# Starting credits on the result, row-maximum, denominator and normalisation semaphores of the two-layer attention kernel, with their wait thresholds

A Trainium2 kernel in raw Bass, reviewed for correctness before it was run.

## The reference

~~~python
import numpy as np
import jax
import jax.numpy as jnp
def _softmax(x, axis=-1):
    return jax.nn.softmax(x, axis=axis)
def _gelu(x):
    return jax.nn.gelu(x, approximate=True)
def _silu(x):
    return jax.nn.silu(x)
def _sigmoid(x):
    return jax.nn.sigmoid(x)
def _layernorm(x, axis=-1, eps=1e-5):
    m = jnp.mean(x, axis=axis, keepdims=True)
    v = jnp.var(x, axis=axis, keepdims=True)
    return (x - m) / jnp.sqrt(v + eps)
def _scatter_add(tgt, idx, src, axis=0):
    return tgt.at[idx].add(src)
def _segment_sum(src, seg, n):
    return jax.ops.segment_sum(src, seg, n)
kernel_name = 'mk_conv_seq_d2_conv_nchw64_778ff8'
def setup_inputs(seed: int = 0):
    np.random.seed(seed)
    _w = jnp.asarray
    def _rec_inputs():
        import jax
        import jax.numpy as jnp
        _gk = jax.random.key(seed)
        x = -0.0009438 + 1 * jax.random.normal(jax.random.fold_in(_gk, 1), (2, 64, 96, 96), jnp.float32)
        return x
    x = _rec_inputs()
    def _L0_conv_setup():
        import jax, jax.numpy as jnp
        import numpy as np
        B, C, IC, H, W = (2, 64, 32, 96, 96)
        key = jax.random.key(seed)
        ks = jax.random.split(key, 8)
        s_in = 1.0 / np.sqrt(C)
        s_ic = 1.0 / np.sqrt(IC)
        return {'x': jax.random.normal(ks[0], (B, C, H, W), dtype=jnp.float32), 'Wg': jax.random.uniform(ks[1], (IC, C), jnp.float32, -s_in, s_in), 'bg': jax.random.uniform(ks[2], (IC,), jnp.float32, -s_in, s_in), 'Wt': jax.random.uniform(ks[3], (IC, C), jnp.float32, -s_in, s_in), 'bt': jax.random.uniform(ks[4], (IC,), jnp.float32, -s_in, s_in), 'Wp': jax.random.uniform(ks[5], (IC, C), jnp.float32, -s_in, s_in), 'bp': jax.random.uniform(ks[6], (IC,), jnp.float32, -s_in, s_in), 'Wo': jax.random.uniform(ks[7], (C, IC), jnp.float32, -s_ic, s_ic), 'bo': jax.random.uniform(jax.random.fold_in(key, 9), (C,), jnp.float32, -s_ic, s_ic)}
    _L0_conv_all = _L0_conv_setup()
    _L0_conv_in = {k: v for k, v in _L0_conv_all.items() if k in ('Wg', 'bg', 'Wt', 'bt', 'Wp', 'bp', 'Wo', 'bo', )}
    del _L0_conv_all
    def _L1_conv_setup():
        import jax, jax.numpy as jnp
        import numpy as np
        key = jax.random.key(seed)
        ks = jax.random.split(key, 7)
        B, C, H, W = (4, 64, 64, 64)
        C8 = C // 8
        return {'x': jax.random.normal(ks[0], (B, C, H, W), dtype=jnp.float32), 'Wq': jax.random.normal(ks[1], (C8, C), dtype=jnp.float32) * 0.05, 'bq': jax.random.normal(ks[2], (C8,), dtype=jnp.float32) * 0.05, 'Wk': jax.random.normal(ks[3], (C8, C), dtype=jnp.float32) * 0.05, 'bk': jax.random.normal(ks[4], (C8,), dtype=jnp.float32) * 0.05, 'Wv': jax.random.normal(ks[5], (C, C), dtype=jnp.float32) * 0.05, 'bv': jax.random.normal(ks[6], (C,), dtype=jnp.float32) * 0.05}
    _L1_conv_all = _L1_conv_setup()
    _L1_conv_in = {k: v for k, v in _L1_conv_all.items() if k in ('Wq', 'bq', 'Wk', 'bk', 'Wv', 'bv', )}
    del _L1_conv_all
    return {
        "x": x,
        "L0_conv_Wg": _L0_conv_in["Wg"],
        "L0_conv_bg": _L0_conv_in["bg"],
        "L0_conv_Wt": _L0_conv_in["Wt"],
        "L0_conv_bt": _L0_conv_in["bt"],
        "L0_conv_Wp": _L0_conv_in["Wp"],
        "L0_conv_bp": _L0_conv_in["bp"],
        "L0_conv_Wo": _L0_conv_in["Wo"],
        "L0_conv_bo": _L0_conv_in["bo"],
        "L1_conv_Wq": _L1_conv_in["Wq"],
        "L1_conv_bq": _L1_conv_in["bq"],
        "L1_conv_Wk": _L1_conv_in["Wk"],
        "L1_conv_bk": _L1_conv_in["bk"],
        "L1_conv_Wv": _L1_conv_in["Wv"],
        "L1_conv_bv": _L1_conv_in["bv"],
    }
def reference(x, L0_conv_Wg, L0_conv_bg, L0_conv_Wt, L0_conv_bt, L0_conv_Wp, L0_conv_bp, L0_conv_Wo, L0_conv_bo, L1_conv_Wq, L1_conv_bq, L1_conv_Wk, L1_conv_bk, L1_conv_Wv, L1_conv_bv):
    import jax
    import jax.numpy as jnp
    def _L0_conv_ref(x, Wg, bg, Wt, bt, Wp, bp, Wo, bo):
        import jax, jax.numpy as jnp
        import numpy as np
        B, C, IC, H, W = (2, 64, 32, 96, 96)
        b, c, h, w = x.shape
        n = h * w
        xf = x.reshape(b, c, n)
        def proj(Wc, bc):
            return jnp.einsum('bcn,oc->bon', xf, Wc) + bc[None, :, None]
        g = proj(Wg, bg)
        theta = proj(Wt, bt)
        phi = proj(Wp, bp)
        scores = jnp.einsum('bcn,bcm->bnm', theta, phi)
        att = jax.nn.softmax(scores, axis=-1)
        y = jnp.einsum('bnm,bcm->bcn', att, g)
        o = jnp.einsum('bcn,oc->bon', y, Wo) + bo[None, :, None]
        return o.reshape(b, c, h, w) + x
    def _L1_conv_ref(x, Wq, bq, Wk, bk, Wv, bv):
        import jax, jax.numpy as jnp
        import numpy as np
        B, C, H, W = x.shape
        N = H * W
        xf = x.reshape(B, C, N)
        q = jnp.einsum('dc,bcn->bnd', Wq, xf) + bq
        k = jnp.einsum('dc,bcn->bdn', Wk, xf) + bk[:, None]
        v = jnp.einsum('dc,bcn->bdn', Wv, xf) + bv[:, None]
        attn = jnp.einsum('bnd,bdm->bnm', q, k)
        attn = jax.nn.softmax(attn, axis=-2)
        out = jnp.einsum('bcm,bnm->bcn', v, attn)
        return out.reshape(B, C, H, W) + x
    def _gn(v, G=32, eps=1e-5):
        B_, C_, H_, W_ = v.shape
        g = v.reshape(B_, G, C_ // G, H_, W_)
        m = jnp.mean(g, axis=(2, 3, 4), keepdims=True)
        s = jnp.var(g, axis=(2, 3, 4), keepdims=True)
        return ((g - m) / jnp.sqrt(s + eps)).reshape(v.shape)
    def _ln_c(v, eps=1e-6):
        m = jnp.mean(v, axis=1, keepdims=True)
        s = jnp.var(v, axis=1, keepdims=True)
        return (v - m) / jnp.sqrt(s + eps)
    def _ln_t(v, eps=1e-5):
        m = jnp.mean(v, axis=-1, keepdims=True)
        s = jnp.var(v, axis=-1, keepdims=True)
        return (v - m) / jnp.sqrt(s + eps)
    def _to_tokens(v):
        B_, C_, H_, W_ = v.shape
        return v.reshape(B_, C_, H_ * W_).transpose(0, 2, 1)
    def _from_tokens(t, like):
        B_, C_, H_, W_ = like.shape
        return t.transpose(0, 2, 1).reshape(B_, C_, H_, W_)
    x = _L0_conv_ref(x, L0_conv_Wg, L0_conv_bg, L0_conv_Wt, L0_conv_bt, L0_conv_Wp, L0_conv_bp, L0_conv_Wo, L0_conv_bo)
    x = _L1_conv_ref(x, L1_conv_Wq, L1_conv_bq, L1_conv_Wk, L1_conv_bk, L1_conv_Wv, L1_conv_bv)
    return x
_drawn_inputs = setup_inputs
def setup_inputs(seed=0):
    import zlib
    import numpy as np
    out = dict(_drawn_inputs(seed))
    spreads = {}
    factors = {'L0_conv_bt': 4.802, 'L0_conv_bp': 8.0, 'L1_conv_bq': 8.0, 'L1_conv_bk': 8.0}
    for name, (base, spread) in spreads.items():
        noise = np.random.default_rng([zlib.crc32(name.encode()), seed]).standard_normal(out[name].shape)
        drawn = base * np.exp(spread * noise) if base else spread * noise
        out[name] = jnp.asarray(drawn.astype(out[name].dtype))
    for name, factor in factors.items():
        out[name] = (out[name] * factor).astype(out[name].dtype)
    return out
~~~

## The kernel before

This version passed the check below.

Parts that the change does not touch are left out, as marked.

~~~python
from contextlib import ExitStack
import concourse.bass as bass
from concourse import mybir
F32 = mybir.dt.float32
F32R = mybir.dt.float32r
ALU = mybir.AluOpType
ACT = mybir.ActivationFunctionType
AX = mybir.AxisListType
BANK = 512
D = 32
P3 = 3 * D
K = 128
W_T, W_P, W_Q, W_K = 0, 2 * P3, 4 * P3, 6 * P3
W_G = 8 * P3
W_V = W_G + 2 * D
W_O = W_V + 2 * 64
W_BG = W_O + 4 * 64
W_BV = W_BG + D
W_BT = W_BV + 64
W_BP, W_BQ, W_BK, W_BO = W_BT + 1, W_BT + 2, W_BT + 3, W_BT + 4
W_COLS = W_BT + 5
def attention_kernel(nc, x, wpack, out):
    B, C, N = x.shape
    H = N // 2
    T = N // 128
    TH = T // 2
    CH = H // BANK
    assert C == 64 and H % BANK == 0 and N % 128 == 0
    PARTS = 3
    PW = H // PARTS
    AW = 384
    AU = H // (2 * AW)
    A_SLOTS = 4
    UW = 3 * BANK
    THIRDS = 3
    THW = N // THIRDS
    assert THW == 2 * UW
    QW = UW // 4
    QD = 352
    B_SLOTS = 4
    PAIRS = T // 2
    JW = 2 * BANK
    NJ = N // JW
    FILLS = CH
    STEPS = 2 * NJ
    assert STEPS == 2 * FILLS and STEPS % 3 == 0
    LAG = 3
    def chunk_of(c, f):
        return (c * CH + f) // 2, (c * CH + f) % 2
    LAST_FILL = [max(f for c in range(2) for f in range(FILLS) if chunk_of(c, f)[0] == j) for j in range(NJ)]
    BY_USE = sorted(range(NJ), key=lambda j: LAST_FILL[j])
    SHARED = BY_USE[:4]
    ORDER = [(0, j) for j in BY_USE] + [(1, j) for j in BY_USE[4:] + SHARED]
    assert all(2 * LAST_FILL[j] + 1 + LAG < STEPS - len(SHARED) for j in SHARED)
    BY_DVE = (1, 5)
    ctx = ExitStack()
    with ctx:
        def sb(name, shape, dt=F32, stack=ctx):
            return stack.enter_context(nc.sbuf_tensor(name, shape, dt))
        def sem(name):
            return ctx.enter_context(nc.semaphore(name))
# ... lines 62 to 71 left out
        with ExitStack() as l0:
# ... lines 73 to 86 left out
            with ExitStack() as pass_b:
                p0 = sb("p0", [128, 4, UW], F32, pass_b)
                psum_p = sb("psum_p", [128, 2, 4, QD], F32, pass_b)
                z_sb = sb("z_sb", [128, 2, QW], F32, pass_b)
                yn = sb("yn", [128, 2 * THIRDS, QW], F32, pass_b)
        with ExitStack() as l1:
            qst = sb("qst", [K, N], F32R, l1)
# ... lines 94 to 103 left out
        kst_d = nc.dram_tensor("kst_d", [P3, N], F32, kind="Internal").ap()
        vT_d = nc.dram_tensor("vT_d", [128, T * 64], F32, kind="Internal").ap()
        ps = ctx.enter_context(nc.psum_tensor("ps", [128, 8, BANK], F32))
        w_in, x_in = sem("w_in"), [sem(f"x_in{k}") for k in range(PARTS)]
        waited = sem("waited")
        id_zero, const_done = sem("id_zero"), sem("const_done")
# ... lines 110 to 112 left out
        d_mm, s_mm, s_abs, s_max = sem("d_mm"), sem("s_mm"), sem("s_abs"), sem("s_max")
        nm_tile, nm_step, nm_t, nm_copied, nm_in = sem("nm_tile"), sem("nm_step"), sem("nm_t"), sem("nm_copied"), sem("nm_in")
        slot_in = [sem(f"slot_in{s}") for s in range(B_SLOTS)]
        st_mm, p_exp, p_summed, p_used = sem("st_mm"), sem("p_exp"), sem("p_summed"), sem("p_used")
        rest_zero, ones_set, q_zero, o_zero, y_copied, z_mm, z_copied, z_inv, y_done = sem("rest_zero"), sem("ones_set"), sem("q_zero"), sem("o_zero"), sem("y_copied"), sem("z_mm"), sem("z_copied"), sem("z_inv"), sem("y_done")
        wo_mm, x1_done = sem("wo_mm"), sem("x1_done")
        kv_out = sem("kv_out")
# ... lines 120 to 123 left out
        fill_mm, fill_copied, fill_dve, fill_pool = sem("fill_mm"), sem("fill_copied"), sem("fill_dve"), sem("fill_pool")
        result_out = [sem(f"result_out{k}") for k in range(PARTS)]
        GT, VT = 6, 4
        jobs0 = ([("theta", h, c) for c in range(CH) for h in range(2)]
# ... lines 128 to 133 left out
        K_JOBS = len(jobs0) + 2 * CH
        V_JOBS = K_JOBS + TH // VT
        JOBS = len(jobs0) + len(jobs1)
        HI_JOBS = sum(n not in "gv" for n, _, _ in jobs0 + jobs1)
# ... lines 138 to 140 left out
            "q": (qst, W_Q, 1, W_BQ), "k": (kst, W_K, 2, W_BK),
        }
        def split_target(name, h, c):
            if name in ("sum", "diff"):
                return psd[0:P3, int(name == "diff"), c * BANK:(c + 1) * BANK], 2, W_BP if name == "sum" else None
            dst, _, lo, bias = stacks[name]
            return dst[0:P3, h * H + c * BANK:h * H + (c + 1) * BANK], lo, bias
        A_CREDIT = 3
        B_CREDIT = 2 * B_SLOTS
        A_UNITS, B_UNITS = T * AU, THIRDS * T * 2
        def unit(k):
            return ps[:, 3 * (k % 2):3 * (k % 2) + 3, :]
        def half_fills(s, main, tail):
            if s < LAG:
                return [(2, STEPS - LAG + s)] if tail else []
            return [(1, s - LAG)] if main else []
        FLUSH = [(2, k) for k in range(STEPS - LAG, STEPS)] + [(1, k) for k in range(STEPS)]
        ACT_FILLS = [f for f in range(FILLS) if f not in BY_DVE]
        def chunk_scores(s):
            return ps[:, 2 * (s % 3):2 * (s % 3) + 2, :]
        def fill_bank(parity, f):
            return 6 + (parity + f) % 2
        def evac_slot(parity, f):
            return (parity * len(ACT_FILLS) + ACT_FILLS.index(f)) % 2
        NM, SS, EE, WW, ES, MIN, SUM, INV = 0, 10, 20, 30, 40, 50, 51, 52
        def pair_steps(eng, step):
            step(0, 0, False, False)
            step(1, 1, True, False)
            with eng.Fori(0, PAIRS // 2 - 1) as i:
                for parity in range(2):
                    step(i * 2 + (2 + parity), parity, True, True)
        def apart(eng):
            eng.sem_inc(waited, 1)
        block = ctx.enter_context(nc.Block())
        @block.sync
        def _(sp):
            def copy_words(to, of):
                return sp.dma_start(to.bitcast(F32), of.bitcast(F32))
            sp.dma_start(w[:, :], wpack).then_inc(w_in, 16)
            sp.sem_inc(p_used, B_CREDIT)
            with sp.Fori(0, B) as b:
                for k in range(PARTS):
                    sp.wait_ge(result_out[k], b * 32)
                    for h in range(2):
                        sp.dma_start(x_sb[64 * h:64 * h + 64, k * PW:(k + 1) * PW],
                                     x[bass.ds(b, 1), :, h * H + k * PW:h * H + (k + 1) * PW]
                                     .rearrange("a c n -> (a c) n")).then_inc(x_in[k], 16)
                def load_theta(s, tile):
                    copy_words(thslot[0:P3, s, :], th[0:P3, bass.ds(tile * 128, 128)]).then_inc(th_in[s], 16)
                sp.wait_ge(proj_lo, b * JOBS + len(jobs0))
                for s in range(A_SLOTS):
                    load_theta(s, s)
                with sp.Fori(0, T // A_SLOTS - 1) as i:
                    for s in range(A_SLOTS):
                        sp.wait_ge(s_mm, b * A_UNITS + i * (A_SLOTS * AU) + (s + 1) * AU)
                        load_theta(s, i * A_SLOTS + (A_SLOTS + s))
                sp.wait_ge(ones_set, b + 1)
                sp.wait_ge(nm_copied, b + 1)
                for r in range(2):
                    copy_words(th[P3 + r:P3 + r + 1, :].rearrange("a (t n) -> a t n", n=128), nmT[:, r, :]).then_inc(nm_in, 16)
                with sp.Fori(0, THIRDS) as third:
                    with sp.Fori(0, T // B_SLOTS) as i:
                        for s in range(B_SLOTS):
                            sp.wait_ge(p_used, b * B_UNITS + third * (2 * T) + i * (2 * B_SLOTS) + 2 * (s + 1))
                            copy_words(phslot[:, s, :], ph[:, bass.ds(i * (B_SLOTS * 128) + s * 128, 128)])\
                                .then_inc(slot_in[s], 16)
                            sp.dma_start(gslot[:, s, :], gT[:, bass.ds(i * (B_SLOTS * D) + s * D, D)])\
                                .then_inc(slot_in[s], 16)
                sp.wait_ge(proj_lo, b * JOBS + K_JOBS)
                for s in range(2):
                    copy_words(kslot[0:P3, s, :], kst[:, s * 256:(s + 1) * 256]).then_inc(k_in[s], 16)
                sp.dma_start(kst_d, kst[:, :].bitcast(F32)).then_inc(kv_out, 16)
                sp.wait_ge(proj_lo, b * JOBS + V_JOBS)
                for s in range(2):
                    sp.dma_start(vslot[:, s, :], vT[:, s * 128:(s + 1) * 128]).then_inc(v_in[s], 16)
                sp.dma_start(vT_d, vT[:, :]).then_inc(kv_out, 16)
                sp.wait_ge(kv_out, b * 32 + 32)
                apart(sp)
                def load_kv(s, pair):
                    sp.dma_start(kslot[0:P3, s, :].bitcast(F32), kst_d[:, bass.ds(pair * 256, 256)]).then_inc(k_in[s], 16)
                    sp.dma_start(vslot[:, s, :], vT_d[:, bass.ds(pair * 128, 128)]).then_inc(v_in[s], 16)
                with sp.Fori(0, PAIRS // 2 - 1) as i:
                    for s in range(2):
                        sp.wait_ge(vw_done, b * T + i * 4 + 2 * (s + 1))
                        load_kv(s, i * 2 + (2 + s))
                for k in range(PARTS):
                    done = (k + 1) * FILLS // PARTS
                    last = (PAIRS - 1, [f for f in BY_DVE if f < done], [f for f in ACT_FILLS if f < done])
                    sp.wait_ge(fill_dve, b * (PAIRS * len(BY_DVE)) + last[0] * len(BY_DVE) + len(last[1]))
                    apart(sp)
                    sp.wait_ge(fill_pool, b * (PAIRS * len(ACT_FILLS)) + last[0] * len(ACT_FILLS) + len(last[2]))
                    for h in range(2):
                        sp.dma_start(out[bass.ds(b, 1), :, h * H + k * PW:h * H + (k + 1) * PW]
                                     .rearrange("a c n -> (a c) n"),
                                     x_sb[64 * h:64 * h + 64, k * PW:(k + 1) * PW]).then_inc(result_out[k], 16)
            for k in range(PARTS):
                sp.wait_ge(result_out[k], B * 32)
        @block.tensor
        def _(pe):
            def project(b, jobs, base):
                for k, (name, h, c) in enumerate(jobs):
                    if k >= 8:
                        pe.wait_ge(proj_lo, b * JOBS + (base + k - 7))
                    if base == 0 and k % (2 * CH // PARTS) == 0 and k < 2 * CH:
                        pe.wait_ge(x_in[k // (2 * CH // PARTS)], b * 32 + 32)
                    o = ps[:, k % 8, :]
                    if name in ("sum", "diff"):
                        mm = nc.tensor.matmul(o[0:P3, :], w_half[:, int(name == "diff"), :],
                                              x_sb[:, c * BANK:(c + 1) * BANK], start=True, stop=True)
                    elif name in stacks:
                        col = stacks[name][1]
                        mm = nc.tensor.matmul(o[0:P3, :], w[:, col + h * P3:col + (h + 1) * P3],
                                              x_sb[:, c * BANK:(c + 1) * BANK], start=True, stop=True)
                    else:
                        col, wide, tiles = (W_G, 2 * D, GT) if name == "g" else (W_V, 2 * 64, VT)
                        for t in range(tiles):
                            mm = nc.tensor.matmul(o[:, t * wide:(t + 1) * wide],
                                                  x_sb[:, (c + t) * 128:(c + t + 1) * 128],
                                                  w[:, col:col + wide], start=True, stop=True)
                    mm.then_inc(proj_mm, 1)
            pe.sem_inc(s_max, A_CREDIT)
            pe.sem_inc(s_abs, A_CREDIT)
            pe.wait_ge(w_half_done, 4)
            pe.wait_ge(const_done, 3)
            with pe.Fori(0, B) as b:
                project(b, jobs0, 0)
                pe.wait_ge(proj_lo, b * JOBS + len(jobs0))
                pe.wait_ge(rest_zero, b * 4 + 4)
                apart(pe)
                with pe.Fori(0, T // A_SLOTS) as i:
                    for s in range(A_SLOTS):
                        pe.wait_ge(th_in[s], b * (16 * T // A_SLOTS) + i * 16 + 16)
                        at = b * A_UNITS + i * (A_SLOTS * AU) + s * AU
                        def half_unit(k, u):
                            for half in range(2):
                                col = (2 * u + half) * AW
                                mm = nc.tensor.matmul(ps[:, 4 * (u % 2) + 2 * k + half, 0:AW], thslot[:, s, :],
                                                      psd[:, k, col:col + AW], start=True, stop=True)
                            mm.then_inc(d_mm if k else s_mm, 1)
                        for u in range(AU + 1):
                            if u < AU:
                                pe.wait_ge(s_abs, at + (u + A_CREDIT - 1))
                                half_unit(1, u)
                            if u >= 1:
                                pe.wait_ge(s_max, at + (u - 1 + A_CREDIT - 1))
                                half_unit(0, u - 1)
                pe.wait_ge(nm_step, b * 2 + 2)
                nc.tensor.transpose(ps[0:T, 0, 0:128], nmh[:, :].bitcast(F32), ident[:, :])
                nc.tensor.transpose(ps[0:T, 0, 128:256], nml[:, :], ident[:, :]).then_inc(nm_t, 1)
                pe.wait_ge(nm_copied, b + 1)
                pe.wait_ge(nm_in, b * 32 + 32)
                pe.wait_ge(ones_set, b + 1)
                apart(pe)
                with pe.Fori(0, THIRDS) as third:
                    def scores(i, k):
                        if k % 2 == 0:
                            pe.wait_ge(slot_in[k // 2 % B_SLOTS],
                                       b * (32 * THIRDS * T // B_SLOTS) + third * (32 * T // B_SLOTS) + i * 32
                                       + 32 * (k // (2 * B_SLOTS) + 1))
                        for c in range(3):
                            mm = nc.tensor.matmul(unit(k)[:, c, :], phslot[:, k // 2 % B_SLOTS, :],
                                                  th[:, bass.ds(third * THW + (k % 2 * UW + c * BANK), BANK)],
                                                  start=True, stop=True)
                        mm.then_inc(st_mm, 1)
                    def products(k):
                        for g in range(4):
                            nc.tensor.matmul(ps[D * g:D * g + D, 6 + k % 2, 0:QW],
                                             gslot[:, k // 2, :], p0[:, k % 4, g * QW:(g + 1) * QW],
                                             start=False, stop=False, skip_group_check=True)
                        for g in range(4):
                            mm = nc.tensor.matmul(ps[D * g:D * g + D, 6 + k % 2, QW:2 * QW - QD],
                                                  ones[:, :], p0[:, k % 4, g * QW + QD:(g + 1) * QW],
                                                  start=False, stop=False, skip_group_check=True)
                        mm.then_inc(p_used, 1)
                    def tiles(i, last):
                        for k in range(2 * B_SLOTS):
                            pe.wait_ge(p_exp, b * B_UNITS + third * (2 * T) + i * (2 * B_SLOTS) + (k + 1))
                            if not last or k + 2 < 2 * B_SLOTS:
                                scores(i, k + 2)
                            products(k)
                    scores(0, 0)
                    scores(0, 1)
                    pe.wait_ge(o_zero, b * (THIRDS + 1) + third + 1)
                    apart(pe)
                    with pe.Fori(0, T // B_SLOTS - 1) as i:
                        tiles(i, False)
                    tiles(T // B_SLOTS - 1, True)
                    pe.wait_ge(p_summed, b * B_UNITS + third * (2 * T) + (2 * T + B_CREDIT))
                    pe.wait_ge(y_copied, b * (2 * THIRDS) + third * 2 + 2)
                    for u in range(2):
                        for g in range(4):
                            mm = nc.tensor.matmul(ps[D * g:D * g + D, 6 + u, 0:QD], ones[:, :],
                                                  psum_p[:, u, g, :], start=True, stop=True)
                    mm.then_inc(z_mm, 1)
                pe.wait_ge(z_copied, b * THIRDS + THIRDS)
                pe.wait_ge(o_zero, b * (THIRDS + 1) + THIRDS + 1)
                for k in range(H // QW):
                    if k < 8 and k % 4 == 0:
                        pe.wait_ge(y_done, b * THIRDS + (THIRDS - 1 + k // 4))
                    if k >= 8:
                        pe.wait_ge(x1_done, b * (H // QW) + (k - 7))
                    for h in range(2):
                        mm = nc.tensor.matmul(ps[64 * h:64 * h + 64, k % 8, 0:QW],
                                              w[:, W_O + 64 * (k % 4):W_O + 64 * (k % 4 + 1)],
                                              yn[:, THIRDS * h + k // 4, :], start=True, stop=True)
                    mm.then_inc(wo_mm, 1)
                pe.wait_ge(x1_done, b * (H // QW) + H // QW)
                project(b, jobs1, len(jobs0))
                pe.wait_ge(proj_lo, b * JOBS + JOBS)
                pe.wait_ge(q_zero, b + 1)
                def half_fill(pair, parity, hf, early):
                    f, tile = hf // 2, hf % 2
                    bank = fill_bank(parity, f)
                    if hf < 2:
                        pe.wait_ge(vw_done, b * T + pair * 2 + (tile + 1))
                    if tile == 0 and not (early and f < 2):
                        back, g = (0, f - 2) if f >= 2 else (1, f + FILLS - 2)
                        mine, by = (BY_DVE, fill_dve) if g in BY_DVE else (ACT_FILLS, fill_copied)
                        pe.wait_ge(by, b * (PAIRS * len(mine)) + pair * len(mine)
                                   + (mine.index(g) + 1 - back * len(mine)))
                    for c in range(2):
                        j, part = chunk_of(c, f)
                        mm = nc.tensor.matmul(ps[64 * c:64 * c + 64, bank, :], vw[:, 2 * parity + tile, j, :],
                                              p1[:, p1_slot(parity, tile, j), part * BANK:(part + 1) * BANK],
                                              start=(tile == 0), stop=(tile == 1))
                    if tile == 1:
                        mm.then_inc(fill_mm, 1)
                def step(pair, parity, main, tail):
                    for s in range(STEPS):
                        if s == 0:
                            pe.wait_ge(k_in[parity], b * (8 * PAIRS) + (pair - parity) * 8 + 16)
                        if s >= 3 or main:
                            pe.wait_ge(t_exp, b * (PAIRS * STEPS) + pair * STEPS + (s - 2))
                        tile, j = ORDER[s]
                        for c in range(2):
                            at = j * JW + c * BANK
                            mm = nc.tensor.matmul(chunk_scores(s)[:, c, :],
                                                  kslot[:, parity, tile * 128:(tile + 1) * 128],
                                                  qst[:, at:at + BANK], start=True, stop=True)
# ... lines 380 to 383 left out
                for back, hf in FLUSH:
                    half_fill(PAIRS - back, (PAIRS - back) % 2, hf, False)
                pe.wait_ge(fill_copied, b * (PAIRS * len(ACT_FILLS)) + PAIRS * len(ACT_FILLS))
                pe.wait_ge(fill_dve, b * (PAIRS * len(BY_DVE)) + PAIRS * len(BY_DVE))
        @block.scalar
        def _(act):
            def project_hi(b, jobs, base):
                for k, (name, h, c) in enumerate(jobs):
                    if name in "gv":
                        continue
                    dst, _, bias = split_target(name, h, c)
                    act.wait_ge(proj_mm, b * JOBS + (base + k + 1))
                    if bias is None:
                        ins = nc.scalar.activation(dst, ps[0:P3, k % 8, :], ACT.Copy)
                    else:
                        ins = nc.scalar.activation(dst, ps[0:P3, k % 8, :], ACT.Identity,
                                                   bias=w[0:P3, bias:bias + 1])
                    ins.then_inc(proj_hi, 1)
            act.wait_ge(w_in, 16)
            with act.Fori(0, B) as b:
                project_hi(b, jobs0, 0)
                with act.Fori(0, T // 2) as i:
                    for u in range(2 * AU):
                        act.wait_ge(d_mm, b * A_UNITS + i * (2 * AU) + (u + 1))
                        act.wait_ge(s_max, b * A_UNITS + i * (2 * AU) + (u + A_CREDIT - 2))
                        at = 4 * (u % 2) + 2
                        nc.scalar.activation(absd[:, u % 3], ps[:, at:at + 2, 0:AW], ACT.Abs).then_inc(s_abs, 1)
                act.wait_ge(nm_t, b + 1)
                nc.scalar.activation(nmT[:, :, :], ps[0:T, 0, 0:256].rearrange("p (r n) -> p r n", r=2), ACT.Copy)\
                    .then_inc(nm_copied, 1)
                with act.Fori(0, THIRDS) as third:
                    with act.Fori(0, T // 2) as i:
                        for k in range(4):
                            at = b * B_UNITS + third * (2 * T) + i * 4 + k
                            act.wait_ge(st_mm, at + 1)
                            act.wait_ge(p_used, at + (1 + B_CREDIT - 4))
                            act.wait_ge(p_summed, at + (1 + B_CREDIT - 4))
                            nc.scalar.activation(p0[:, k, :], unit(k).rearrange("p a n -> p (a n)"), ACT.Exp)\
                                .then_inc(p_exp, 1)
                    act.wait_ge(p_used, b * B_UNITS + third * (2 * T) + (2 * T + B_CREDIT))
                    act.wait_ge(y_done, b * THIRDS + third)
                    nc.scalar.activation(yn[:, bass.ds(third * 2, 2), :], ps[:, 6:8, 0:QW], ACT.Copy)\
                        .then_inc(y_copied, 1)
                    nc.scalar.activation(z_sb[:, :, QD:QW], ps[:, 6:8, QW:2 * QW - QD], ACT.Copy).then_inc(y_copied, 1)
                    act.wait_ge(z_mm, b * THIRDS + third + 1)
                    nc.scalar.activation(z_sb[:, :, 0:QD], ps[:, 6:8, 0:QD], ACT.Copy).then_inc(z_copied, 1)
                project_hi(b, jobs1, len(jobs0))
                act.wait_ge(kv_out, b * 32 + 32)
                for s in range(2):
                    act.wait_ge(k_in[s], b * (8 * PAIRS) + 16)
                    act.wait_ge(v_in[s], b * (8 * PAIRS) + 16)
                def copy_fill(pair, parity, f, early):
                    e = evac_slot(parity, f)
                    n = ACT_FILLS.index(f)
                    act.wait_ge(fill_mm, b * (PAIRS * FILLS) + pair * FILLS + (f + 1))
                    if not (early and n < 2):
                        act.wait_ge(fill_pool, b * (PAIRS * len(ACT_FILLS)) + pair * len(ACT_FILLS) + (n - 1))
                    nc.scalar.activation(evac[:, e, :], ps[:, fill_bank(parity, f), :], ACT.Copy)\
                        .then_inc(fill_copied, 1)
                def step(pair, parity, main, tail):
                    for s in range(STEPS):
                        tile, j = ORDER[s]
                        act.wait_ge(t_max, b * (PAIRS * STEPS) + pair * STEPS + (s + 1))
                        shared = tile == 1 and j in SHARED
                        if main if shared else tail:
                            act.wait_ge(fill_mm, b * (PAIRS * FILLS) + pair * FILLS
                                        + (LAST_FILL[j] + 1 - (1 if shared else 2) * FILLS))
                        st = stat[:, tile, :]
                        nc.scalar.activation(p1[:, p1_slot(parity, tile, j), :],
                                             chunk_scores(s).rearrange("p a n -> p (a n)"),
                                             ACT.Exp, bias=st[:, NM + j:NM + j + 1],
                                             accum_out=st[:, SS + j:SS + j + 1]).then_inc(t_exp, 1)
                        if s % NJ == NJ - 1:
                            act.wait_ge(m_min, b * T + pair * 2 + (tile + 1))
                            nc.scalar.activation(st[:, EE:EE + NJ], st[:, NM:NM + NJ], ACT.Exp,
                                                 bias=st[:, MIN:MIN + 1], scale=-1.0).then_inc(m_exp, 1)
                        for back, hf in half_fills(s, main, tail):
                            if hf % 2 and hf // 2 in ACT_FILLS:
                                copy_fill(pair - back, (parity + back) % 2, hf // 2, back == 1 and not tail)
                pair_steps(act, step)
                for back, hf in FLUSH:
                    if hf % 2 and hf // 2 in ACT_FILLS:
                        copy_fill(PAIRS - back, (PAIRS - back) % 2, hf // 2, False)
        @block.vector
        def _(dve):
            def project_lo(b, jobs, base, hi_base):
                his = 0
                for k, (name, h, c) in enumerate(jobs):
                    if name in "gv":
                        bias, wide, dst, n = (W_BG, D, gT, GT) if name == "g" else (W_BV, 64, vT, VT)
                        dve.wait_ge(proj_mm, b * JOBS + (base + k + 1))
                        nc.vector.tensor_tensor(
                            dst[:, :].rearrange("p (h t d) -> p h t d", h=2, d=wide)[:, :, c:c + n, :],
                            ps[:, k % 8, 0:2 * n * wide].rearrange("p (t h d) -> p h t d", h=2, d=wide),
                            w[:, bias:bias + wide].unsqueeze(1).unsqueeze(1).broadcast_to((128, 2, n, wide)),
                            ALU.add).then_inc(proj_lo, 1)
                        continue
                    his += 1
                    dst, lo, bias = split_target(name, h, c)
                    r = slice(D * lo, D * lo + D)
                    dve.wait_ge(proj_hi, b * HI_JOBS + (hi_base + his))
                    if bias is None:
                        ins = nc.vector.tensor_tensor(dst[r, :], ps[r, k % 8, :], dst[r, :].bitcast(F32), ALU.subtract)
                    else:
                        ins = nc.vector.scalar_tensor_tensor(
                            out=dst[r, :], in0=ps[r, k % 8, :], scalar=w[r, bias:bias + 1],
                            in1=dst[r, :].bitcast(F32), op0=ALU.add, op1=ALU.subtract)
                    ins.then_inc(proj_lo, 1)
            dve.sem_inc(p_summed, B_CREDIT)
            dve.wait_ge(w_in, 16)
            for h in range(2):
                r = slice(64 * h, 64 * h + 64)
                wp = w[r, W_P + h * P3:W_P + (h + 1) * P3]
                for k in range(2):
                    nc.vector.tensor_scalar(w_half[r, k, :], wp, -0.5 if h and k else 0.5, None, ALU.mult)\
                        .then_inc(w_half_done, 1)
            with dve.Fori(0, B) as b:
                project_lo(b, jobs0, 0, 0)
                with dve.Fori(0, T // 4) as i:
                    for u in range(4 * AU):
                        if u == 0:
                            dve.wait_ge(nm_tile, b * (T // 4) + i)
                        dve.wait_ge(s_mm, b * A_UNITS + i * (4 * AU) + (u + 1))
                        dve.wait_ge(s_abs, b * A_UNITS + i * (4 * AU) + (u + 1 + A_CREDIT))
                        apart(dve)
                        at = 4 * (u % 2)
                        nc.vector.tensor_tensor_reduce(
                            out=absd[:, u % 3], in0=ps[:, at:at + 2, 0:AW], in1=absd[:, u % 3], scale=1.0,
                            scalar=-3.0e38, op0=ALU.add, op1=ALU.max,
                            accum_out=part[:, u // AU, u % AU:u % AU + 1]).then_inc(s_max, 1)
                    dve.wait_ge(s_max, b * A_UNITS + i * (4 * AU) + (4 * AU + A_CREDIT))
                    nc.vector.tensor_reduce(negmax[:, bass.ds(i * 4, 4)], part[:, :, :], AX.X, ALU.max, negate=True)\
                        .then_inc(nm_tile, 1)
                dve.wait_ge(nm_tile, b * (T // 4) + T // 4)
                nc.vector.tensor_copy(nmh[:, :], negmax[:, :]).then_inc(nm_step, 1)
                dve.wait_ge(nm_step, b * 2 + 1)
                nc.vector.tensor_tensor(nml[:, :], negmax[:, :], nmh[:, :].bitcast(F32), ALU.subtract)\
                    .then_inc(nm_step, 1)
                nc.vector.memset(ps[:, 6:8, 0:2 * QW - QD], 0.0).then_inc(o_zero, 1)
                with dve.Fori(0, THIRDS) as third:
                    def sums(i, first):
                        for k in range(4):
                            dve.wait_ge(p_exp, b * B_UNITS + third * (2 * T) + i * 4 + (k + 1))
                            mine = p0[:, k, :].rearrange("p (g q) -> p g q", g=4)[:, :, 0:QD]
                            if first and k < 2:
                                if k == 0:
                                    dve.wait_ge(z_mm, b * THIRDS + third)
                                nc.vector.tensor_copy(psum_p[:, k], mine).then_inc(p_summed, 1)
                                continue
                            dve.wait_ge(p_summed, b * B_UNITS + third * (2 * T) + i * 4 + (k - 1 + B_CREDIT))
                            nc.vector.tensor_tensor(psum_p[:, k % 2], mine, psum_p[:, k % 2], ALU.add)\
                                .then_inc(p_summed, 1)
                    sums(0, True)
                    apart(dve)
                    with dve.Fori(0, T // 2 - 1) as i:
                        sums(i + 1, False)
                    dve.wait_ge(z_copied, b * THIRDS + third + 1)
                    apart(dve)
                    nc.vector.memset(ps[:, 6:8, 0:2 * QW - QD], 0.0).then_inc(o_zero, 1)
                    dve.wait_ge(y_copied, b * (2 * THIRDS) + third * 2 + 2)
                    nc.vector.reciprocal(z_sb[:, :, :], z_sb[:, :, :]).then_inc(z_inv, 1)
                    dve.wait_ge(z_inv, b * THIRDS + third + 1)
                    y = yn[:, bass.ds(third * 2, 2), :]
                    nc.vector.tensor_tensor(y, y, z_sb[:, :, :], ALU.mult).then_inc(y_done, 1)
                    apart(dve)
                for k in range(H // QW):
                    dve.wait_ge(wo_mm, b * (H // QW) + (k + 1))
                    xs = x_sb[:, k * QW:(k + 1) * QW]
                    nc.vector.scalar_tensor_tensor(out=xs, in0=ps[:, k % 8, 0:QW], scalar=w[:, W_BO:W_BO + 1],
                                                   in1=xs, op0=ALU.add, op1=ALU.add).then_inc(x1_done, 1)
                project_lo(b, jobs1, len(jobs0), HI_JOBS0)
                FIRST = BY_DVE[0]
                def add_fill(pair, parity, f, first):
                    dve.wait_ge(fill_mm, b * (PAIRS * FILLS) + pair * FILLS + (f + 1))
                    n = BY_DVE.index(f)
                    if not first:
                        dve.wait_ge(fill_dve, b * (PAIRS * len(BY_DVE)) + pair * len(BY_DVE) + n)
                    xs = x_sb[:, f * BANK:(f + 1) * BANK]
                    nc.vector.tensor_tensor(xs, ps[:, fill_bank(parity, f), :], xs, ALU.add).then_inc(fill_dve, 1)
                def factors(pair, tile, early):
                    st = stat[:, tile, :]
                    dve.wait_ge(m_exp, b * T + pair * 2 + (tile + 1))
                    nc.vector.tensor_tensor_reduce(out=st[:, ES:ES + NJ], in0=st[:, EE:EE + NJ], in1=st[:, SS:SS + NJ],
                                                   scale=1.0, scalar=0.0, op0=ALU.mult, op1=ALU.add,
                                                   accum_out=st[:, SUM:SUM + 1]).then_inc(m_sum, 1)
                    dve.wait_ge(m_sum, b * T + pair * 2 + (tile + 1))
                    nc.vector.reciprocal(st[:, INV:INV + 1], st[:, SUM:SUM + 1]).then_inc(m_inv, 1)
# ... lines 571 to 600 left out
        def _(pool):
# ... lines 602 to 609 left out
            with pool.Fori(0, B) as b:
# ... lines 611 to 620 left out
                FIRST = ACT_FILLS[0]
# ... lines 622 to 676 left out
def kernel(**inputs):
# ... lines 678 to 681 left out
    B, C, HH, WWD = a["x"].shape
# ... lines 683 to 688 left out
    aps = [nc.dram_tensor(n, v.shape, mybir.dt.from_np(v.dtype), kind="ExternalInput").ap() for n, v in arrays.items()]
    out = nc.dram_tensor("out", (B, C, HH * WWD), F32, kind="ExternalOutput").ap()
# ... lines 691 to 694 left out
~~~

## The change

The kernel orders buffer reuse across batches, thirds and tiles with counting semaphores, and several of these waits had a threshold of zero on their first trip. This version gives `result_out`, `nm_tile`, `z_mm` and `y_done` a starting credit, as `s_max`, `s_abs`, `p_used` and `p_summed` already have. Every wait on the four is raised by the same credit, so the first trip waits for a real increment and later trips mean what they meant before. No data movement or arithmetic changes.

~~~diff
--- before.py
+++ after.py
@@ -177,11 +177,13 @@
             def copy_words(to, of):
                 return sp.dma_start(to.bitcast(F32), of.bitcast(F32))
             sp.dma_start(w[:, :], wpack).then_inc(w_in, 16)
             sp.sem_inc(p_used, B_CREDIT)
+            for k in range(PARTS):
+                sp.sem_inc(result_out[k], 32)
             with sp.Fori(0, B) as b:
                 for k in range(PARTS):
-                    sp.wait_ge(result_out[k], b * 32)
+                    sp.wait_ge(result_out[k], b * 32 + 32)
                     for h in range(2):
                         sp.dma_start(x_sb[64 * h:64 * h + 64, k * PW:(k + 1) * PW],
                                      x[bass.ds(b, 1), :, h * H + k * PW:h * H + (k + 1) * PW]
                                      .rearrange("a c n -> (a c) n")).then_inc(x_in[k], 16)
@@ -233,9 +235,9 @@
                         sp.dma_start(out[bass.ds(b, 1), :, h * H + k * PW:h * H + (k + 1) * PW]
                                      .rearrange("a c n -> (a c) n"),
                                      x_sb[64 * h:64 * h + 64, k * PW:(k + 1) * PW]).then_inc(result_out[k], 16)
             for k in range(PARTS):
-                sp.wait_ge(result_out[k], B * 32)
+                sp.wait_ge(result_out[k], B * 32 + 32)
         @block.tensor
         def _(pe):
             def project(b, jobs, base):
                 for k, (name, h, c) in enumerate(jobs):
@@ -259,8 +261,9 @@
                                                   w[:, col:col + wide], start=True, stop=True)
                     mm.then_inc(proj_mm, 1)
             pe.sem_inc(s_max, A_CREDIT)
             pe.sem_inc(s_abs, A_CREDIT)
+            pe.sem_inc(z_mm, 1)
             pe.wait_ge(w_half_done, 4)
             pe.wait_ge(const_done, 3)
             with pe.Fori(0, B) as b:
                 project(b, jobs0, 0)
@@ -335,9 +338,9 @@
                 pe.wait_ge(z_copied, b * THIRDS + THIRDS)
                 pe.wait_ge(o_zero, b * (THIRDS + 1) + THIRDS + 1)
                 for k in range(H // QW):
                     if k < 8 and k % 4 == 0:
-                        pe.wait_ge(y_done, b * THIRDS + (THIRDS - 1 + k // 4))
+                        pe.wait_ge(y_done, b * THIRDS + (THIRDS + k // 4))
                     if k >= 8:
                         pe.wait_ge(x1_done, b * (H // QW) + (k - 7))
                     for h in range(2):
                         mm = nc.tensor.matmul(ps[64 * h:64 * h + 64, k % 8, 0:QW],
@@ -420,13 +423,13 @@
                             act.wait_ge(p_summed, at + (1 + B_CREDIT - 4))
                             nc.scalar.activation(p0[:, k, :], unit(k).rearrange("p a n -> p (a n)"), ACT.Exp)\
                                 .then_inc(p_exp, 1)
                     act.wait_ge(p_used, b * B_UNITS + third * (2 * T) + (2 * T + B_CREDIT))
-                    act.wait_ge(y_done, b * THIRDS + third)
+                    act.wait_ge(y_done, b * THIRDS + third + 1)
                     nc.scalar.activation(yn[:, bass.ds(third * 2, 2), :], ps[:, 6:8, 0:QW], ACT.Copy)\
                         .then_inc(y_copied, 1)
                     nc.scalar.activation(z_sb[:, :, QD:QW], ps[:, 6:8, QW:2 * QW - QD], ACT.Copy).then_inc(y_copied, 1)
-                    act.wait_ge(z_mm, b * THIRDS + third + 1)
+                    act.wait_ge(z_mm, b * THIRDS + third + 2)
                     nc.scalar.activation(z_sb[:, :, 0:QD], ps[:, 6:8, 0:QD], ACT.Copy).then_inc(z_copied, 1)
                 project_hi(b, jobs1, len(jobs0))
                 act.wait_ge(kv_out, b * 32 + 32)
                 for s in range(2):
@@ -489,8 +492,10 @@
                             out=dst[r, :], in0=ps[r, k % 8, :], scalar=w[r, bias:bias + 1],
                             in1=dst[r, :].bitcast(F32), op0=ALU.add, op1=ALU.subtract)
                     ins.then_inc(proj_lo, 1)
             dve.sem_inc(p_summed, B_CREDIT)
+            dve.sem_inc(nm_tile, 1)
+            dve.sem_inc(y_done, 1)
             dve.wait_ge(w_in, 16)
             for h in range(2):
                 r = slice(64 * h, 64 * h + 64)
                 wp = w[r, W_P + h * P3:W_P + (h + 1) * P3]
@@ -501,9 +506,9 @@
                 project_lo(b, jobs0, 0, 0)
                 with dve.Fori(0, T // 4) as i:
                     for u in range(4 * AU):
                         if u == 0:
-                            dve.wait_ge(nm_tile, b * (T // 4) + i)
+                            dve.wait_ge(nm_tile, b * (T // 4) + i + 1)
                         dve.wait_ge(s_mm, b * A_UNITS + i * (4 * AU) + (u + 1))
                         dve.wait_ge(s_abs, b * A_UNITS + i * (4 * AU) + (u + 1 + A_CREDIT))
                         apart(dve)
                         at = 4 * (u % 2)
@@ -513,9 +518,9 @@
                             accum_out=part[:, u // AU, u % AU:u % AU + 1]).then_inc(s_max, 1)
                     dve.wait_ge(s_max, b * A_UNITS + i * (4 * AU) + (4 * AU + A_CREDIT))
                     nc.vector.tensor_reduce(negmax[:, bass.ds(i * 4, 4)], part[:, :, :], AX.X, ALU.max, negate=True)\
                         .then_inc(nm_tile, 1)
-                dve.wait_ge(nm_tile, b * (T // 4) + T // 4)
+                dve.wait_ge(nm_tile, b * (T // 4) + T // 4 + 1)
                 nc.vector.tensor_copy(nmh[:, :], negmax[:, :]).then_inc(nm_step, 1)
                 dve.wait_ge(nm_step, b * 2 + 1)
                 nc.vector.tensor_tensor(nml[:, :], negmax[:, :], nmh[:, :].bitcast(F32), ALU.subtract)\
                     .then_inc(nm_step, 1)
@@ -526,9 +531,9 @@
                             dve.wait_ge(p_exp, b * B_UNITS + third * (2 * T) + i * 4 + (k + 1))
                             mine = p0[:, k, :].rearrange("p (g q) -> p g q", g=4)[:, :, 0:QD]
                             if first and k < 2:
                                 if k == 0:
-                                    dve.wait_ge(z_mm, b * THIRDS + third)
+                                    dve.wait_ge(z_mm, b * THIRDS + third + 1)
                                 nc.vector.tensor_copy(psum_p[:, k], mine).then_inc(p_summed, 1)
                                 continue
                             dve.wait_ge(p_summed, b * B_UNITS + third * (2 * T) + i * 4 + (k - 1 + B_CREDIT))
                             nc.vector.tensor_tensor(psum_p[:, k % 2], mine, psum_p[:, k % 2], ALU.add)\
~~~

## The check

The check is the build for the chip, then a run in the instruction-level simulator with its race detector on. The run must end, and the outputs must be finite and agree with the reference within bounds. The ways it can end:

A. it passes
B. a data race: two accesses to the same memory (SBUF, PSUM or DRAM) that nothing orders, a PSUM bank conflict among them
C. a semaphore race: a wait that different increments can meet, or an increment or clear that is not ordered with a wait and can change what the wait sees
D. deadlock or hang: instructions wait on each other for ever, whether the build finds the cycle, the simulator stops, or the run times out
E. NaN or inf turns up in an output or on the way
F. wrong values: finite, but they differ from the reference by more than the check allows
G. a read of memory that was never written or still holds another tile's data, or an access out of bounds
H. the build refuses the kernel: no space, an operand or instruction that the hardware rules do not allow, or a check of the builder such as low-precision accumulation
I. the chip stops the program with an error

## The review, before the run

The sizes are N=9216, H=4608, T=72, AU=6, THIRDS=3, PARTS=3, H//QW=12 and B=2. Only semaphore values change, so the test is that each wait, less its credit, still names the same event.

**`result_out[k]`, credit 32.** The SP queue adds it before its loop. Each batch adds two stores of 16 per part.
- The reload wait is `b * 32 + 32`. At b=0 it needs 32, which is the credit alone, since no store has been issued. At b=1 it needs 64, the credit plus both stores of batch 0.
- The final wait needs 96, which is 32 + 2·32.
- No partial sum of store completions can meet either threshold early, so the stores out of `x_sb` stay ordered before its reload.
- This is the only credit on a semaphore that DMAs also raise. The Trainium skill's DMA page advises a dedicated semaphore that is zero at its first DMA use, and this departs from that. The credit is a multiple of 16 and comes from the queue that issues the DMAs, earlier in program order. The counting is therefore exact.

**`nm_tile`, credit 1.** DVE adds both the credit and the later increments. There are T//4=18 increments per batch.
- The wait at `u == 0` needs `b*18 + i + 1`, meaning all earlier `tensor_reduce` reads of `part` are complete.
- The wait before `nmh` needs `b*18 + 19`, meaning all 18 reductions of this batch. Both equal the old conditions.

**`z_mm`, credit 1.** PE adds the credit before its loop and one increment per third.
- DVE waits `b*3 + third + 1` before `tensor_copy(psum_p[:, k], mine)`. Removing the credit leaves b·3+third earlier denominator matmuls, so `psum_p` is free. At b=1, third=0 it needs 4, which is 1+3.
- ACT waits `b*3 + third + 2` before reading `ps[:, 6:8, 0:QD]`, so this third's matmul has landed. Had this threshold stayed at +1, the credit would have let ACT read early. It was moved.

**`y_done`, credit 1.** DVE adds the credit and one increment per third.
- ACT waits `b*3 + third + 1` before overwriting `yn` and `z_sb`, so the previous third's multiply is done. At third 0 of batch 0 the DVE credit alone releases it.
- PE waits `b*3 + 3 + k//4` at k=0 and k=4. At k=0 it reads `yn` slots 0 and 3. Slot 3 is written in third 1, so two multiplies are needed, and 3−1=2. At k=4 it reads slots 1 and 4. Slot 4 needs all three, and 4−1=3. Slots 2 and 5, used from k=8, are covered by that wait.

**Semaphore races.** Three credits come from the engine that makes the later increments, ahead of them in program order. `dve.sem_inc(p_summed, B_CREDIT)` already has this form and passes. The fourth precedes the store DMAs on their own queue. No two sources can compete to meet one threshold.

**Deadlock.** Each credit is issued unconditionally before its engine's first wait that could block. The new first-trip dependencies, PE start to DVE and DVE start to ACT, form no cycle.

**PSUM and memory.** Banks 6 and 7 are still ordered by `y_copied`, `z_mm`, `z_copied` and `o_zero`. `o_zero`, `z_copied` and `z_inv` received no credit and their thresholds are untouched, which is consistent.

**Numerics, shapes, initialisation.** No operand, dtype or address changes. The largest new count is 96, small beside the existing `t_exp` counts.

**Least trust.** The GpSimd block is mostly not shown. If it waits on `y_done` or `z_mm`, for example before zeroing `qst` over layer-0 memory, an unraised threshold would release it one third early and race. Every visible use was raised, and the natural guards for that memset are `x1_done` or `wo_mm`. Second is the credit on a DMA semaphore.

A 0.87, B 0.04, C 0.03, D 0.02, E 0.003, F 0.007, G 0.005, H 0.02, I 0.005

Forecast: A

## The result

The version passed the check.

## Which parts matter

Each of these was run through the same check:

- the change without its part at lines 339 to 424 (from `pe.wait_ge(y_done, b * THIRDS + (THIRDS - 1 + k // 4))`) of the kernel before: failed with a data race ("RaceCondition: Single-core race (core 0) / WRITE(yn) without proper synchronization with prior op READ(yn) which is PE instruction #6612, but this WRITE is only synchronized with PE instructions through #6596. / Prior Instruction I-1235 :  PE Matmult out=[dt.float32@ps_set+265728:[[4096, 64], [1, 384]]] in=[dt.float32@yn_set+1536:[[2304, 128], [1, 384]], dt.float32@w_set+1152:[[1317, 128], [1, 64]]] start_tensor_calc=True stop_tensor_calc=True tile_size=(128, 64) tile_position=(0, 64)  update:S[wo_mm]++1")
- the change without its part at lines 493 to 505 (from `dve.wait_ge(w_in, 16)`) of the kernel before: deadlocked ("DeadlockException: Deadlock detected! / simulate(): machine quiescent with 11 timeline(s) still parked — deadlock: /   core 0 I-175: parked on SemWait { wait: SyncWait { sync_type: semaphore, id: 122, ant_name: Some("nm_copied"), wait_mode: sem_ge_reg, wait_value: None, wait_reg: Some("SP_tmp_171") }, receive_overhead_ns: 0 }")
- the change without its part at lines 517 to 530 (from `dve.wait_ge(nm_tile, b * (T // 4) + T // 4)`) of the kernel before: failed with a data race ("RaceCondition: Single-core race (core 0) / READ(negmax) without proper synchronization with prior op WRITE(negmax) which is DVE instruction #946, but this READ is only synchronized with DVE instructions through #945. / Prior Instruction I-3753 : DVE TensorReduce out=[dt.float32@negmax_set:R[DVE_tmp_3758][[72, 128], [1, 4]]] in=[dt.float32@part_set:[[24, 128], [6, 4], [1, 6]]] op=AluOpType.max axis=AxisListType.X negate=True  update:S[nm_tile]++1")

## Why

A starting credit of c leaves the meaning of every wait as it was only if it is added once and every wait on that semaphore rises by c. The pass and the three runs with a part left out show both halves of this rule.

**`y_done`, PE side.** The multiply `nc.vector.tensor_tensor(y, y, z_sb[:, :, :], ALU.mult).then_inc(y_done, 1)` rewrites two slots of `yn` per third. PE later reads slots `THIRDS * h + k // 4`. At k=4 it needs slots 1 and 4, and slot 4 belongs to the last third. `b * THIRDS + (THIRDS + k // 4)` gives 4 there at b=0: the credit plus three multiplies. The old threshold of 3 would accept the credit plus two.

The first run kept the credit with the old `y_done` waits of PE and ACT, and it raced on `yn`. The matmul it names reads offset 1536 = 4·384, which is slot 4. Its output 265728 = 64·4096 + 7·512 is bank 7 at partition 64, so k=7 and h=1. That is the sixteenth matmul after the denominator matmuls. This fits #6612 against #6596 if matmuls alone are counted. The unordered write is then the last third's multiply, which is ordered after PE only up to those denominator matmuls, through `z_mm` and `z_copied`.

**`nm_tile`, after the loop.** There are T//4=18 reductions per batch. At b=0, `b * (T // 4) + T // 4 + 1` is 19: the credit plus 18. The third run kept 18 there, so the last `tensor_reduce` was not covered. The detector reported the read of `negmax` as ordered through #945, while the write is #946. Writer and reader are both on DVE. The Trainium skill ("VectorE: DVE Perf Modes") says program order alone does not make such a read safe.

**The credits themselves.** The second run left out `dve.sem_inc(nm_tile, 1)`, `dve.sem_inc(y_done, 1)` and the raise of the `u == 0` wait, and it deadlocked. In code order, DVE finishes 18 reductions of batch 0 and then waits for 19 before `nmh`. Both `nm_step` increments come after that wait. PE waits for `nm_step` before the transposes that raise `nm_t`. ACT waits for `nm_t` before the copy that raises `nm_copied`. SP waits for `nm_copied`, and that is the parked wait the tool prints. DVE as the root is counted from the code; the message names only SP.

**`z_mm`.** ACT needs `b * THIRDS + third + 2`, the credit plus this third's denominator matmul, before it reads `ps[:, 6:8, 0:QD]`. At +1 it could read before that matmul (not run). The third run also left the DVE wait on `z_mm` low, but its report is about `negmax`. That DVE wait has a second guard in the code: `dve.wait_ge(z_copied, b * THIRDS + third + 1)` closes the previous third, and ACT raises `z_copied` only after its own `z_mm` wait.

**`result_out`.** The reload needs 32 and then 64; the final wait needs 96 = 32 + 2·32. With the old thresholds and the credit, the end would not cover the last stores (not run).

**Not settled.** No run isolates the ACT wait on `y_done`, either wait on `z_mm`, the `u == 0` wait, or any part of `result_out`. The ACT wait on `y_done` may be backed by `p_summed`: the exponentials of a third wait for sums that DVE issues after the previous third's multiply.

## On a chip

The pass does not show how a chip treats `result_out`, which now holds 32 from `sp.sem_inc` before any store DMA raises it. The Trainium skill ("DMA: Bandwidth & Descriptors") asks for a dedicated semaphore that is 0 at its first DMA use, and no chip run is shown.

## The review in hindsight

The forecast of A was right. The deciding step was to subtract the credit from each threshold and name the event that remains. For PE on `y_done` the review wrote that slot 4 "needs all three, and 4−1=3"; the first run raced on exactly that slot once the raise was left out. For `nm_tile` it found the waits "equal the old conditions", and the third run shows the final one is off by a single reduction without the raise.

Its suspicion of the DMA-raised semaphore did not fail the check. No real flaw shows. It could have added that the DVE wait on `z_mm` is also covered by `z_copied`, so that threshold carries less of the risk than the ACT one.

## What to carry to other kernels

When a counting semaphore gets a starting credit, list every wait on it on every engine and subtract the credit: what remains must be the event the access needs. The Trainium skill's DMA page asks that a semaphore that DMAs raise be 0 at its first DMA use; the credit on `result_out` departs from that and passed the check, but no chip run is shown. A wait left low can become a race one trip early, even between two instructions of one engine; raised waits without the credit can become a deadlock. The wait that the tool prints in a deadlock may stand several engines away from the short count, so follow the chain back in code order.
